# Separate queue and semaphores for the held-block loads, ring-only lane counting, and a reordered held list

A Trainium2 kernel in raw Bass, reviewed for correctness before it was run.

## The reference

~~~python
import numpy as np
import jax
import jax.numpy as jnp
def _softmax(x, axis=-1):
    return jax.nn.softmax(x, axis=axis)
def _gelu(x):
    return jax.nn.gelu(x, approximate=True)
def _silu(x):
    return jax.nn.silu(x)
def _sigmoid(x):
    return jax.nn.sigmoid(x)
def _layernorm(x, axis=-1, eps=1e-05):
    m = jnp.mean(x, axis=axis, keepdims=True)
    v = jnp.var(x, axis=axis, keepdims=True)
    return (x - m) / jnp.sqrt(v + eps)
def _scatter_add(tgt, idx, src, axis=0):
    return tgt.at[idx].add(src)
def _segment_sum(src, seg, n):
    return jax.ops.segment_sum(src, seg, n)
kernel_name = 'mk_adj_resnorm_d1_adj_r2_fc2b85'
def setup_inputs(seed: int=0):
    np.random.seed(seed)
    _w = jnp.asarray
    def _rec_inputs():
        import jax
        import jax.numpy as jnp
        _gk = jax.random.key(seed)
        x = -0.000929 + 1 * jax.random.normal(jax.random.fold_in(_gk, 1), (8192, 128), jnp.float32)
        _a = jax.random.bernoulli(jax.random.fold_in(_gk, 2), 0.000488281, (8192, 8192))
        _a = jnp.logical_or(_a, jnp.eye(8192, dtype=bool))
        _af = _a.astype(jnp.float32)
        _af = _af * jax.random.uniform(jax.random.fold_in(_gk, 3), (8192, 8192), jnp.float32, 0.05, 1)
        adj = _af
        return (x, adj)
    x, adj = _rec_inputs()
    def _L0_gnn_setup():
        import jax, jax.numpy as jnp
        import numpy as np
        N, D = (4096, 128)
        key = jax.random.key(seed)
        k1, k2 = jax.random.split(key)
        h = jax.random.normal(k1, (N, D), dtype=jnp.float32)
        adj = jax.random.uniform(k2, (N, N), dtype=jnp.float32)
        I = jnp.eye(N, dtype=jnp.float32)
        lambda_ = jnp.array(1.0, dtype=jnp.float32)
        return {'h': h, 'adj': adj, 'I': I, 'lambda_': lambda_}
    _L0_gnn_all = _L0_gnn_setup()
    _L0_gnn_in = {k: v for k, v in _L0_gnn_all.items() if k in ('lambda_',)}
    del _L0_gnn_all
    return {'x': x, 'adj': adj, 'L0_gnn_lambda_': _L0_gnn_in['lambda_']}
def reference(x, adj, L0_gnn_lambda_):
    import jax
    import jax.numpy as jnp
    def _L0_gnn_ref(h, adj, I, lambda_):
        import jax, jax.numpy as jnp
        import numpy as np
        N, D = (4096, 128)
        lambda_max = 1.0 + jax.nn.relu(lambda_)
        alpha = (2.0 * lambda_max - 2.0) / lambda_max
        beta = 2.0 / lambda_max
        Ak = alpha * I + beta * adj
        row_sum = Ak.sum(axis=1)
        d_inv_sqrt = jnp.power(row_sum, -0.5)
        d_inv_sqrt = jnp.where(jnp.isinf(d_inv_sqrt), 0.0, d_inv_sqrt)
        A = d_inv_sqrt[:, None] * Ak * d_inv_sqrt[None, :]
        return A @ h
    eye = jnp.eye(8192, dtype=adj.dtype)
    x = _layernorm(x + _L0_gnn_ref(x, adj, eye, L0_gnn_lambda_), axis=-1)
    return x
_drawn_inputs = setup_inputs
def setup_inputs(seed=0):
    import zlib
    import numpy as np
    out = dict(_drawn_inputs(seed))
    spreads = {}
    factors = {}
    for name, (base, spread) in spreads.items():
        noise = np.random.default_rng([zlib.crc32(name.encode()), seed]).standard_normal(out[name].shape)
        drawn = base * np.exp(spread * noise) if base else spread * noise
        out[name] = jnp.asarray(drawn.astype(out[name].dtype))
    for name, factor in factors.items():
        out[name] = (out[name] * factor).astype(out[name].dtype)
    return out
~~~

## The kernel before

This version passed the check below.

~~~python
from contextlib import ExitStack
import concourse.bass as bass
from concourse import mybir
ALU = mybir.AluOpType
ACT = mybir.ActivationFunctionType
AX = mybir.AxisListType
F32 = mybir.dt.float32
P = 128
K = 4
W = P * K
D = 128
EPS = 1e-5
BAND = 3
RING = 6
LANES = 4
BANKS = 4
TURN_LAG = 2
BEFORE_ROW = 2
MIXED = 4
SUMS = 2
def gnn_resnorm(nc, x, adj, lam, out):
    N = x.shape[0]
    NP = N // W
    LAST = NP - 1
    adj_rows = adj.rearrange("c r p f -> (c r p) f")
    x_rows = x.rearrange("(r p k) d -> (r p) (k d)", p=P, k=K)
    out_rows = out.rearrange("(r p k) d -> (r p) (k d)", p=P, k=K)
    class Step:
        def __init__(self, t, before):
            self.t = t
            self.held = [t] + [r for r in range(t - BAND, t) if r >= 0] if t >= 0 else []
            self.pairs = max(0, LAST - (t + 1 + BAND))
            self.tail = LAST - t - self.pairs
            self.again = max(0, t - BAND)
            self.width = 2 if t >= 0 else 1
            if before is None:
                self.load0 = self.ring0 = self.prod0 = self.sum0 = 0
            else:
                self.load0, self.ring0, self.prod0, self.sum0 = before.ends
            w, cols = self.width, self.width - 1
            self.load_tail = self.load0 + w * self.pairs
            self.ring_tail = self.ring0 + w * self.pairs
            self.load_again = self.load_tail + w * self.tail
            self.ring_again = self.ring_tail + cols * self.tail
            self.prod_pairs = self.prod0 + len(self.held)
            self.prod_tail = self.prod_pairs + cols * self.pairs
            self.prod_again = self.prod_tail + cols * self.tail
            self.sum_tail = self.sum0 + w * self.pairs
            self.sum_end = self.sum_tail + w * self.tail
            self.ends = (self.load_again + self.again, self.ring_again + self.again,
                         self.prod_again + self.again, self.sum_end)
            self.after_row = self.again - min(BEFORE_ROW, self.again)
    steps = []
    for t in range(-1, NP):
        steps.append(Step(t, steps[-1] if steps else None))
    final = steps[-1]
    def repeat(eng, count, unroll, body, first=0, apart=0):
        for s in range(first, first + apart):
            body(s, s, 0)
        first, count = first + apart, count - apart
        full = count // unroll
        if full >= 2:
            with eng.Fori(0, full) as i:
                for j in range(unroll):
                    body(i * unroll + (first + j), first + j, i)
        else:
            full = 0
        for s in range(first + full * unroll, first + count):
            body(s, s, 0)
    with ExitStack() as ctx:
        def sb(name, shape):
            return ctx.enter_context(nc.sbuf_tensor(name, shape, F32))
        def ps(name, shape):
            return ctx.enter_context(nc.psum_tensor(name, shape, F32))
        def sem(name):
            return ctx.enter_context(nc.semaphore(name))
        acc = sb("acc", [P, NP * W])
        part = sb("part", [P, NP * W])
        ring = sb("ring", [P, RING * K * W])
        held = sb("held", [P, (BAND + 1) * (BAND + 2) // 2 * K * W])
        block_sum = sb("block_sum", [P, SUMS * W])
        xin = sb("xin", [P, 2, W])
        y = sb("y", [P, 2, W])
        ones = sb("ones", [P, 1])
        neg_half = sb("neg_half", [P, K])
        ident = sb("ident", [P, P])
        lam_sb = sb("lam_sb", [P, 1])
        coef = sb("coef", [P, 8])
        alpha, beta = coef[:, 4:5], coef[:, 3:4]
        rs = sb("rs", [P, 5, K])
        d_all = sb("d_all", [P, NP * K])
        d_sq = sb("d_sq", [P, NP * K])
        own = sb("own", [P, NP * K])
        nbr = sb("nbr", [P, NP * K])
        stats = sb("stats", [P, 2, K, 6])
        mv = sb("mv", [P, 2, K, 2])
        rstd = sb("rstd", [P, 2, K])
        var_eps = sb("var_eps", [P, 2, K])
        shift = sb("shift", [P, 2, K])
        nmean = sb("nmean", [P, 2, K])
        prod = ps("prod", [P, BANKS * 512])
        row_ps = ps("row_ps", [P, 512])
        turned = ps("turned", [P, 2, 512])
        lane = [sem(f"load_lane{j}") for j in range(LANES)]
        ring_free = sem("ring_free")
        summed = sem("summed")
        part_added = sem("part_added")
        multiplied = sem("multiplied")
        gathered = sem("gathered")
        row_summed = sem("row_summed")
        pow_asked = sem("pow_asked")
        pow_done = sem("pow_done")
        y_ready = sem("y_ready")
        x_loaded = [sem(f"x_loaded{j}") for j in range(2)]
        lam_loaded = sem("lam_loaded")
        pool_set = sem("pool_set")
        ident_set = sem("ident_set")
        dve_chain = sem("dve_chain")
        pool_chain = sem("pool_chain")
        scales_ready = sem("scales_ready")
        xe_loaded = [sem(f"xe_loaded{j}") for j in range(2)]
        transposed = sem("transposed")
        nbr_scaled = sem("nbr_scaled")
        own_scaled = sem("own_scaled")
        stats_done = sem("stats_done")
        norm_ready = sem("norm_ready")
        normed = sem("normed")
        stored = [sem(f"stored{j}") for j in range(2)]
        def slot(q):
            return ring[:, bass.ds((q % RING) * (K * W), K * W)]
        def held_slot(r, c):
            d = c - r
            s = d * (d + 1) // 2 + c % (d + 1)
            return held[:, s * K * W:(s + 1) * K * W]
        def adj_block(c, r):
            return adj_rows[bass.ds((c * NP + r) * P, P), :]
        def bank(m):
            return prod[:, bass.ds((m % BANKS) * 512, 512)]
        def sum_buf(e):
            return block_sum[:, bass.ds((e % SUMS) * W, W)]
        def panel(t, r):
            return t[:, bass.ds(r * W, W)]
        def wait_load(eng, base, per, unroll, i, extra=0):
            value = base // LANES + 1 + extra + i * (per * unroll // LANES)
            if not isinstance(value, int) or value > 0:
                eng.wait_ge(lane[base % LANES], value * 16)
        def pair_unroll(w):
            return LANES // w
        def epilogue_rows():
            return final.held + list(range(final.again))
        def result(e):
            return out_buf[:, (e % 2) * W:(e % 2 + 1) * W]
        out_buf = held[:, 0:2 * W]
        own_x = held[:, 2 * W:4 * W]
        mixed = held[:, 4 * W:(4 + MIXED) * W]
        block = ctx.enter_context(nc.Block())
        @block.sync
        def _(sp):
            sp.dma_start(lam_sb[:, :], lam[0:1, 0:1].to_broadcast([P, 1])).then_inc(lam_loaded, 16)
            def load(dst, src, n, per, unroll, i):
                wait_load(sp, n, per, unroll, i, extra=-1)
                sp.dma_start(dst, src).then_inc(lane[n % LANES], 16)
            def load_ring(q, qbase, src, n, per, unroll, i):
                if qbase >= RING:
                    sp.wait_ge(ring_free, q - (RING - 1))
                load(slot(q), src, n, per, unroll, i)
            for st in steps:
                t, w = st.t, st.width
                u = pair_unroll(w)
                def pair(s, base, i):
                    n, q = st.load0 + w * base, st.ring0 + w * s
                    qb = st.ring0 + w * base
                    load_ring(q, qb, adj_block(LAST - s, t + 1), n, w, u, i)
                    if t >= 0:
                        load_ring(q + 1, qb + 1, adj_block(t, s + (t + 1)), n + 1, w, u, i)
                repeat(sp, st.pairs, u, pair, apart=RING if t < 0 else 0)
                for s in range(st.tail):
                    n, q = st.load_tail + w * s, st.ring_tail + s
                    c = LAST - st.pairs - s
                    if t >= 0 and s == 0:
                        sp.wait_ge(multiplied, st.prod_pairs)
                    load(held_slot(t + 1, c), adj_block(c, t + 1), n, 0, 0, 0)
                    if t >= 0:
                        load_ring(q, q, adj_block(t, t + 1 + st.pairs + s), n + 1, 0, 0, 0)
                def again(s, base, i):
                    load_ring(st.ring_again + s, st.ring_again + base, adj_block(t, s),
                              st.load_again + base, 1, LANES, i)
                repeat(sp, st.again, LANES, again)
        @block.tensor
        def _(pe):
            def product(rhs, m, mbase, t):
                if mbase >= BANKS:
                    pe.wait_ge(gathered, m - (BANKS - 1))
                for k in range(K):
                    mm = pe.matmul(bank(m), y[:, t % 2, k * D:(k + 1) * D], rhs[:, k * W:(k + 1) * W],
                                   start=(k == 0), stop=(k == K - 1))
                mm.then_inc(multiplied, 1)
            def row_sums(r, sums):
                pe.wait_ge(part_added, sums)
                for k in range(K):
                    mm = pe.matmul(row_ps[:, k:k + 1], part[:, r * W + k:(r + 1) * W:K], ones[:, :],
                                   start=True, stop=True)
                mm.then_inc(row_summed, 1)
            def turn(e):
                r = epilogue_rows()[e]
                pe.wait_ge(gathered, final.prod0 + e + 1)
                if e == 0:
                    pe.wait_ge(ident_set, 1)
                if e >= 2:
                    pe.wait_ge(nbr_scaled, e - 1)
                for k in range(K):
                    mm = pe.transpose(turned[:, e % 2, k * P:(k + 1) * P],
                                      acc[:, r * W + k:(r + 1) * W:K], ident[:, :])
                mm.then_inc(transposed, 1)
            pe.wait_ge(pool_set, 1)
            for st in steps:
                t, w = st.t, st.width
                u = pair_unroll(w)
                if t >= 0:
                    pe.wait_ge(y_ready, t + 1)
                    for j, r in enumerate(st.held):
                        product(held_slot(r, t), st.prod0 + j, st.prod0 + j, t)
                    def pair(s, base, i):
                        wait_load(pe, st.load0 + w * base + 1, w, u, i)
                        product(slot(st.ring0 + 1 + w * s), st.prod_pairs + s, st.prod_pairs + base, t)
                    repeat(pe, st.pairs, u, pair, apart=BANKS - 1 if t == 0 else 0)
                    for s in range(st.tail):
                        wait_load(pe, st.load_tail + w * s + 1, 0, 0, 0)
                        product(slot(st.ring_tail + s), st.prod_tail + s, st.prod_tail + s, t)
                if t == LAST:
                    break
                def again(s, base, i):
                    wait_load(pe, st.load_again + base, 1, LANES, i)
                    product(slot(st.ring_again + s), st.prod_again + s, st.prod_again + base, t)
                repeat(pe, st.again - st.after_row, LANES, again)
                row_sums(t + 1, st.sum_end)
                repeat(pe, st.after_row, LANES, again, first=st.again - st.after_row)
            for e in range(NP + TURN_LAG):
                if len(final.held) <= e < NP:
                    s = e - len(final.held)
                    wait_load(pe, final.load_again + s, 0, 0, 0)
                    product(slot(final.ring_again + s), final.prod0 + e, final.prod0 + e, LAST)
                if e >= len(final.held):
                    for f in range(e - TURN_LAG if e > len(final.held) else 0, e - TURN_LAG + 1):
                        turn(f)
        @block.vector
        def _(dve):
            link_count = [0]
            def link(ins):
                link_count[0] += 1
                ins.then_inc(dve_chain, 1)
                dve.wait_ge(dve_chain, link_count[0])
            link(nc.vector.memset(ones[:, :], 1.0))
            dve.wait_ge(lam_loaded, 16)
            link(nc.vector.tensor_scalar(coef[:, 0:1], lam_sb[:, :], 0.0, 1.0, ALU.max, ALU.add))
            link(nc.vector.reciprocal(coef[:, 1:2], coef[:, 0:1]))
            link(nc.vector.tensor_scalar(coef[:, 2:3], coef[:, 0:1], 2.0, -2.0, ALU.mult, ALU.add))
            link(nc.vector.tensor_scalar(beta, coef[:, 1:2], 2.0, None, ALU.mult))
            link(nc.vector.tensor_tensor(alpha, coef[:, 2:3], coef[:, 1:2], ALU.mult))
            dve.wait_ge(pool_set, 1)
            def block_sums(src, e, ebase, done=None):
                if ebase >= SUMS:
                    dve.wait_ge(part_added, e - (SUMS - 1))
                nc.vector.tensor_reduce(sum_buf(e), src.rearrange("p (k i) -> p i k", k=K), AX.X,
                                        ALU.add).then_inc(summed, 1)
            def free_slots(sums, count):
                dve.wait_ge(summed, sums)
                dve.sem_inc(ring_free, count)
            def gather(m, r):
                nc.vector.tensor_tensor(panel(acc, r), panel(acc, r), bank(m), ALU.add).then_inc(gathered, 1)
            def scale_x(r):
                dve.wait_ge(row_summed, r + 1)
                link(nc.vector.tensor_scalar(rs[:, 0, :], row_ps[:, 0:K], beta, alpha, ALU.mult, ALU.add))
                link(nc.vector.tensor_scalar(rs[:, 1, :], rs[:, 0, :], 0.0, None, ALU.is_equal))
                nc.vector.tensor_tensor(rs[:, 2, :], rs[:, 0, :], rs[:, 1, :], ALU.add).then_inc(pow_asked, 1)
                link(nc.vector.tensor_scalar(rs[:, 3, :], rs[:, 1, :], -1.0, 1.0, ALU.mult, ALU.add))
                dve.wait_ge(pow_done, r + 1)
                d = d_all[:, r * K:(r + 1) * K]
                link(nc.vector.tensor_tensor(d, rs[:, 4, :], rs[:, 3, :], ALU.mult))
                dve.wait_ge(x_loaded[r % 2], 16 * (r // 2 + 1))
                nc.vector.tensor_tensor(y[:, r % 2, :].rearrange("p (k d) -> p k d", k=K),
                                        xin[:, r % 2, :].rearrange("p (k d) -> p k d", k=K),
                                        d.unsqueeze(2).to_broadcast([P, K, D]), ALU.mult).then_inc(y_ready, 1)
            for st in steps[:-1]:
                t, w = st.t, st.width
                u = pair_unroll(w)
                for j, r in enumerate(st.held):
                    dve.wait_ge(multiplied, st.prod0 + j + 1)
                    gather(st.prod0 + j, r)
                def pair(s, base, i):
                    n, q, e = st.load0 + w * base, st.ring0 + w * s, st.sum0 + w * s
                    eb = st.sum0 + w * base
                    wait_load(dve, n, w, u, i)
                    block_sums(slot(q), e, eb)
                    if t >= 0:
                        wait_load(dve, n + 1, w, u, i)
                        block_sums(slot(q + 1), e + 1, eb + 1)
                        dve.wait_ge(multiplied, st.prod_pairs + s + 1)
                        free_slots(e + 2, 2)
                        gather(st.prod_pairs + s, s + (t + 1))
                    else:
                        free_slots(e + 1, 1)
                repeat(dve, st.pairs, u, pair, apart=SUMS if t < 0 else 0)
                for s in range(st.tail):
                    n, q, e = st.load_tail + w * s, st.ring_tail + s, st.sum_tail + w * s
                    c = LAST - st.pairs - s
                    wait_load(dve, n, 0, 0, 0)
                    block_sums(held_slot(t + 1, c), e, e)
                    if t >= 0:
                        wait_load(dve, n + 1, 0, 0, 0)
                        block_sums(slot(q), e + 1, e + 1)
                        dve.wait_ge(multiplied, st.prod_tail + s + 1)
                        free_slots(e + 2, 1)
                        gather(st.prod_tail + s, t + 1 + st.pairs + s)
                def again(s, base, i):
                    dve.wait_ge(multiplied, st.prod_again + s + 1)
                    dve.sem_inc(ring_free, 1)
                    gather(st.prod_again + s, s)
                repeat(dve, st.again - st.after_row, LANES, again)
                scale_x(t + 1)
                repeat(dve, st.after_row, LANES, again, first=st.again - st.after_row)
            dve.wait_ge(y_ready, NP)
            nc.vector.tensor_scalar(nbr[:, :], d_all[:, :], beta, None, ALU.mult)
            link(nc.vector.tensor_tensor(d_sq[:, :], d_all[:, :], d_all[:, :], ALU.mult))
            nc.vector.tensor_scalar(own[:, :], d_sq[:, :], alpha, 1.0, ALU.mult, ALU.add).then_inc(scales_ready, 1)
            def panel_stats(e):
                b = e % 2
                dve.wait_ge(nbr_scaled, e + 1)
                dve.wait_ge(own_scaled, e + 1)
                if e >= 2:
                    dve.wait_ge(norm_ready, e - 1)
                m = mixed[:, e % MIXED * W:(e % MIXED + 1) * W]
                link(nc.vector.tensor_tensor(m, m, own_x[:, b * W:(b + 1) * W], ALU.add))
                for k in range(K):
                    ins = nc.vector.bn_stats(stats[:, b, k, :], m[:, k * D:(k + 1) * D])
                link(ins)
                for k in range(K):
                    ins = nc.vector.bn_aggr(mv[:, b, k, :], stats[:, b, k, :])
                ins.then_inc(stats_done, 1)
            lag = TURN_LAG + 1
            for e in range(NP + lag):
                if e < NP:
                    dve.wait_ge(multiplied, final.prod0 + e + 1)
                    if e >= len(final.held):
                        dve.sem_inc(ring_free, 1)
                    gather(final.prod0 + e, epilogue_rows()[e])
                if e >= lag:
                    panel_stats(e - lag)
        @block.gpsimd
        def _(pool):
            link_count = [0]
            def link(ins):
                link_count[0] += 1
                ins.then_inc(pool_chain, 1)
                pool.wait_ge(pool_chain, link_count[0])
            nc.gpsimd.memset(part[:, :], 0.0)
            nc.gpsimd.memset(neg_half[:, :], -0.5)
            link(nc.gpsimd.memset(ident[:, :], 0.0))
            nc.gpsimd.affine_select(out=ident[:, :], in_=ident[:, :], compare_op=ALU.not_equal, fill=1.0,
                                    base=0, pattern=[[-1, P]], channel_multiplier=1).then_inc(ident_set, 1)
            nc.gpsimd.memset(acc[:, :], 0.0).then_inc(pool_set, 1)
            pool.wait_ge(pool_set, 1)
            def add_sums(e, ebase, r):
                pool.wait_ge(summed, e + 1)
                if ebase >= 1:
                    pool.wait_ge(part_added, e)
                nc.gpsimd.tensor_tensor(panel(part, r), panel(part, r), sum_buf(e),
                                        ALU.add).then_inc(part_added, 1)
            for st in steps[:-1]:
                t, w = st.t, st.width
                def pair(s, base, i):
                    e = st.sum0 + w * s
                    add_sums(e, st.sum0 + w * base, t + 1)
                    if t >= 0:
                        add_sums(e + 1, st.sum0 + w * base + 1, s + (t + 1))
                repeat(pool, st.pairs + st.tail, 2, pair, apart=1 if t < 0 else 0)
                pool.wait_ge(pow_asked, t + 2)
                nc.gpsimd.tensor_tensor(rs[:, 4, :], rs[:, 2, :], neg_half[:, :], ALU.pow).then_inc(pow_done, 1)
            def norm_scales(e):
                b = e % 2
                pool.wait_ge(stats_done, e + 1)
                if e >= 2:
                    pool.wait_ge(normed, e - 1)
                nc.gpsimd.tensor_scalar(nmean[:, b, :], mv[:, b, :, 0], -1.0, None, ALU.mult)
                link(nc.gpsimd.tensor_scalar(var_eps[:, b, :], mv[:, b, :, 1], EPS, None, ALU.add))
                link(nc.gpsimd.tensor_tensor(rstd[:, b, :], var_eps[:, b, :], neg_half[:, :], ALU.pow))
                nc.gpsimd.tensor_tensor(shift[:, b, :], nmean[:, b, :], rstd[:, b, :],
                                        ALU.mult).then_inc(norm_ready, 1)
            pool.wait_ge(scales_ready, 1)
            pool.wait_ge(multiplied, final.prod_pairs)
            for e in range(NP + 1):
                if e < NP:
                    r, b = epilogue_rows()[e], e % 2
                    pool.wait_ge(xe_loaded[b], 16 * (e // 2 + 1))
                    if e >= 2:
                        pool.wait_ge(stats_done, e - 1)
                    nc.gpsimd.tensor_tensor(
                        own_x[:, b * W:(b + 1) * W].rearrange("p (k d) -> p k d", k=K),
                        xin[:, b, :].rearrange("p (k d) -> p k d", k=K),
                        own[:, r * K:(r + 1) * K].unsqueeze(2).to_broadcast([P, K, D]),
                        ALU.mult).then_inc(own_scaled, 1)
                if e >= 1:
                    norm_scales(e - 1)
        @block.scalar
        def _(act):
            for r in range(NP):
                if r >= 2:
                    act.wait_ge(y_ready, r - 1)
                act.dma_start(xin[:, r % 2, :], x_rows[r * P:(r + 1) * P, :]).then_inc(x_loaded[r % 2], 16)
            def load_x(e):
                r = epilogue_rows()[e]
                if e >= 2:
                    act.wait_ge(own_scaled, e - 1)
                act.dma_start(xin[:, e % 2, :], x_rows[r * P:(r + 1) * P, :]).then_inc(xe_loaded[e % 2], 16)
            act.wait_ge(scales_ready, 1)
            load_x(0)
            act.wait_ge(multiplied, final.prod_pairs)
            for e in range(NP + 2):
                if e + 1 < NP:
                    load_x(e + 1)
                if e < NP:
                    r, b = epilogue_rows()[e], e % 2
                    act.wait_ge(transposed, e + 1)
                    m0 = e % MIXED * W
                    if e >= MIXED:
                        act.wait_ge(stats_done, e - MIXED + 1)
                    for k in range(K):
                        ins = nc.scalar.activation(mixed[:, m0 + k * D:m0 + (k + 1) * D],
                                                   turned[:, b, k * P:(k + 1) * P], ACT.Copy,
                                                   scale=nbr[:, r * K + k:r * K + k + 1])
                    ins.then_inc(nbr_scaled, 1)
                if e >= 2:
                    f, b = e - 2, e % 2
                    m0 = f % MIXED * W
                    act.wait_ge(norm_ready, f + 1)
                    if f >= 2:
                        act.wait_ge(stored[b], 16 * (f // 2))
                    for k in range(K):
                        ins = nc.scalar.activation(result(f)[:, k * D:(k + 1) * D],
                                                   mixed[:, m0 + k * D:m0 + (k + 1) * D], ACT.Identity,
                                                   bias=shift[:, b, k:k + 1], scale=rstd[:, b, k:k + 1])
                    ins.then_inc(normed, 1)
                    r = epilogue_rows()[f]
                    act.wait_ge(normed, f + 1)
                    act.dma_start(out_rows[r * P:(r + 1) * P, :], result(f)).then_inc(stored[b], 16)
            for j in range(2):
                act.wait_ge(stored[j], 16 * (NP // 2))
def kernel(x, adj, L0_gnn_lambda_):
    import numpy as np
    import concourse.bacc as bacc
    from concourse.bass_utils import run_bass_kernel_spmd
    x, adj, lam = np.asarray(x), np.asarray(adj), np.asarray(L0_gnn_lambda_)
    NP = x.shape[0] // W
    blocks = adj.reshape(NP, W, NP, P, K).transpose(2, 0, 3, 4, 1).reshape(NP, NP, P, K * W)
    arrays = {"x_dram": np.ascontiguousarray(x), "adj_dram": np.ascontiguousarray(blocks),
              "lam_dram": np.ascontiguousarray(lam.reshape(1, 1))}
    nc = bacc.Bacc("TRN2", target_bir_lowering=False, num_devices=1)
    args = [nc.dram_tensor(n, a.shape, mybir.dt.from_np(a.dtype), kind="ExternalInput").ap()
            for n, a in arrays.items()]
    out = nc.dram_tensor("out_dram", x.shape, F32, kind="ExternalOutput").ap()
    gnn_resnorm(nc, *args, out)
    r = run_bass_kernel_spmd(nc, [arrays], core_ids=[0])
    return r.results[0]["out_dram"]
~~~

## The change

The near-diagonal adjacency blocks kept in `held` move from the sync queue to the scalar queue, so that refilling them no longer blocks the streaming ring loads. Each diagonal distance gets its own completion semaphore, and the four lane semaphores count ring loads only. `Step.held` is now in ascending row order, so products free the held slots in the order the scalar queue refills them. Each refill waits for the one product that last used its slot, where the sync queue waited for the step's whole held group.

~~~diff
--- before.py
+++ after.py
@@ -27,29 +27,26 @@
     out_rows = out.rearrange("(r p k) d -> (r p) (k d)", p=P, k=K)
     class Step:
         def __init__(self, t, before):
             self.t = t
-            self.held = [t] + [r for r in range(t - BAND, t) if r >= 0] if t >= 0 else []
+            self.held = [r for r in range(t - BAND, t + 1) if r >= 0] if t >= 0 else []
             self.pairs = max(0, LAST - (t + 1 + BAND))
             self.tail = LAST - t - self.pairs
             self.again = max(0, t - BAND)
             self.width = 2 if t >= 0 else 1
             if before is None:
-                self.load0 = self.ring0 = self.prod0 = self.sum0 = 0
+                self.ring0 = self.prod0 = self.sum0 = 0
             else:
-                self.load0, self.ring0, self.prod0, self.sum0 = before.ends
+                self.ring0, self.prod0, self.sum0 = before.ends
             w, cols = self.width, self.width - 1
-            self.load_tail = self.load0 + w * self.pairs
             self.ring_tail = self.ring0 + w * self.pairs
-            self.load_again = self.load_tail + w * self.tail
             self.ring_again = self.ring_tail + cols * self.tail
             self.prod_pairs = self.prod0 + len(self.held)
             self.prod_tail = self.prod_pairs + cols * self.pairs
             self.prod_again = self.prod_tail + cols * self.tail
             self.sum_tail = self.sum0 + w * self.pairs
             self.sum_end = self.sum_tail + w * self.tail
-            self.ends = (self.load_again + self.again, self.ring_again + self.again,
-                         self.prod_again + self.again, self.sum_end)
+            self.ends = (self.ring_again + self.again, self.prod_again + self.again, self.sum_end)
             self.after_row = self.again - min(BEFORE_ROW, self.again)
     steps = []
     for t in range(-1, NP):
         steps.append(Step(t, steps[-1] if steps else None))
@@ -100,9 +97,10 @@
         nmean = sb("nmean", [P, 2, K])
         prod = ps("prod", [P, BANKS * 512])
         row_ps = ps("row_ps", [P, 512])
         turned = ps("turned", [P, 2, 512])
-        lane = [sem(f"load_lane{j}") for j in range(LANES)]
+        lane = [sem(f"ring_lane{j}") for j in range(LANES)]
+        held_loaded = [sem(f"held_loaded{d}") for d in range(BAND + 1)]
         ring_free = sem("ring_free")
         summed = sem("summed")
         part_added = sem("part_added")
         multiplied = sem("multiplied")
@@ -143,8 +141,10 @@
         def wait_load(eng, base, per, unroll, i, extra=0):
             value = base // LANES + 1 + extra + i * (per * unroll // LANES)
             if not isinstance(value, int) or value > 0:
                 eng.wait_ge(lane[base % LANES], value * 16)
+        def wait_held(eng, r, c):
+            eng.wait_ge(held_loaded[c - r], (r + 1) * 16)
         def pair_unroll(w):
             return LANES // w
         def epilogue_rows():
             return final.held + list(range(final.again))
@@ -156,36 +156,27 @@
         block = ctx.enter_context(nc.Block())
         @block.sync
         def _(sp):
             sp.dma_start(lam_sb[:, :], lam[0:1, 0:1].to_broadcast([P, 1])).then_inc(lam_loaded, 16)
-            def load(dst, src, n, per, unroll, i):
-                wait_load(sp, n, per, unroll, i, extra=-1)
-                sp.dma_start(dst, src).then_inc(lane[n % LANES], 16)
-            def load_ring(q, qbase, src, n, per, unroll, i):
+            def load(q, qbase, src, per, unroll, i):
                 if qbase >= RING:
                     sp.wait_ge(ring_free, q - (RING - 1))
-                load(slot(q), src, n, per, unroll, i)
+                wait_load(sp, qbase, per, unroll, i, extra=-1)
+                sp.dma_start(slot(q), src).then_inc(lane[qbase % LANES], 16)
             for st in steps:
                 t, w = st.t, st.width
                 u = pair_unroll(w)
                 def pair(s, base, i):
-                    n, q = st.load0 + w * base, st.ring0 + w * s
-                    qb = st.ring0 + w * base
-                    load_ring(q, qb, adj_block(LAST - s, t + 1), n, w, u, i)
+                    q, qb = st.ring0 + w * s, st.ring0 + w * base
+                    load(q, qb, adj_block(LAST - s, t + 1), w, u, i)
                     if t >= 0:
-                        load_ring(q + 1, qb + 1, adj_block(t, s + (t + 1)), n + 1, w, u, i)
+                        load(q + 1, qb + 1, adj_block(t, s + (t + 1)), w, u, i)
                 repeat(sp, st.pairs, u, pair, apart=RING if t < 0 else 0)
-                for s in range(st.tail):
-                    n, q = st.load_tail + w * s, st.ring_tail + s
-                    c = LAST - st.pairs - s
-                    if t >= 0 and s == 0:
-                        sp.wait_ge(multiplied, st.prod_pairs)
-                    load(held_slot(t + 1, c), adj_block(c, t + 1), n, 0, 0, 0)
-                    if t >= 0:
-                        load_ring(q, q, adj_block(t, t + 1 + st.pairs + s), n + 1, 0, 0, 0)
+                if t >= 0:
+                    for s in range(st.tail):
+                        load(st.ring_tail + s, st.ring_tail + s, adj_block(t, t + 1 + st.pairs + s), 0, 0, 0)
                 def again(s, base, i):
-                    load_ring(st.ring_again + s, st.ring_again + base, adj_block(t, s),
-                              st.load_again + base, 1, LANES, i)
+                    load(st.ring_again + s, st.ring_again + base, adj_block(t, s), 1, LANES, i)
                 repeat(sp, st.again, LANES, again)
         @block.tensor
         def _(pe):
             def product(rhs, m, mbase, t):
@@ -220,26 +211,26 @@
                     pe.wait_ge(y_ready, t + 1)
                     for j, r in enumerate(st.held):
                         product(held_slot(r, t), st.prod0 + j, st.prod0 + j, t)
                     def pair(s, base, i):
-                        wait_load(pe, st.load0 + w * base + 1, w, u, i)
+                        wait_load(pe, st.ring0 + w * base + 1, w, u, i)
                         product(slot(st.ring0 + 1 + w * s), st.prod_pairs + s, st.prod_pairs + base, t)
                     repeat(pe, st.pairs, u, pair, apart=BANKS - 1 if t == 0 else 0)
                     for s in range(st.tail):
-                        wait_load(pe, st.load_tail + w * s + 1, 0, 0, 0)
+                        wait_load(pe, st.ring_tail + s, 0, 0, 0)
                         product(slot(st.ring_tail + s), st.prod_tail + s, st.prod_tail + s, t)
                 if t == LAST:
                     break
                 def again(s, base, i):
-                    wait_load(pe, st.load_again + base, 1, LANES, i)
+                    wait_load(pe, st.ring_again + base, 1, LANES, i)
                     product(slot(st.ring_again + s), st.prod_again + s, st.prod_again + base, t)
                 repeat(pe, st.again - st.after_row, LANES, again)
                 row_sums(t + 1, st.sum_end)
                 repeat(pe, st.after_row, LANES, again, first=st.again - st.after_row)
             for e in range(NP + TURN_LAG):
                 if len(final.held) <= e < NP:
                     s = e - len(final.held)
-                    wait_load(pe, final.load_again + s, 0, 0, 0)
+                    wait_load(pe, final.ring_again + s, 0, 0, 0)
                     product(slot(final.ring_again + s), final.prod0 + e, final.prod0 + e, LAST)
                 if e >= len(final.held):
                     for f in range(e - TURN_LAG if e > len(final.held) else 0, e - TURN_LAG + 1):
                         turn(f)
@@ -287,28 +278,27 @@
                 for j, r in enumerate(st.held):
                     dve.wait_ge(multiplied, st.prod0 + j + 1)
                     gather(st.prod0 + j, r)
                 def pair(s, base, i):
-                    n, q, e = st.load0 + w * base, st.ring0 + w * s, st.sum0 + w * s
-                    eb = st.sum0 + w * base
-                    wait_load(dve, n, w, u, i)
+                    q, e = st.ring0 + w * s, st.sum0 + w * s
+                    qb, eb = st.ring0 + w * base, st.sum0 + w * base
+                    wait_load(dve, qb, w, u, i)
                     block_sums(slot(q), e, eb)
                     if t >= 0:
-                        wait_load(dve, n + 1, w, u, i)
+                        wait_load(dve, qb + 1, w, u, i)
                         block_sums(slot(q + 1), e + 1, eb + 1)
                         dve.wait_ge(multiplied, st.prod_pairs + s + 1)
                         free_slots(e + 2, 2)
                         gather(st.prod_pairs + s, s + (t + 1))
                     else:
                         free_slots(e + 1, 1)
                 repeat(dve, st.pairs, u, pair, apart=SUMS if t < 0 else 0)
                 for s in range(st.tail):
-                    n, q, e = st.load_tail + w * s, st.ring_tail + s, st.sum_tail + w * s
-                    c = LAST - st.pairs - s
-                    wait_load(dve, n, 0, 0, 0)
+                    q, e, c = st.ring_tail + s, st.sum_tail + w * s, LAST - st.pairs - s
+                    wait_held(dve, t + 1, c)
                     block_sums(held_slot(t + 1, c), e, e)
                     if t >= 0:
-                        wait_load(dve, n + 1, 0, 0, 0)
+                        wait_load(dve, q, 0, 0, 0)
                         block_sums(slot(q), e + 1, e + 1)
                         dve.wait_ge(multiplied, st.prod_tail + s + 1)
                         free_slots(e + 2, 1)
                         gather(st.prod_tail + s, t + 1 + st.pairs + s)
@@ -402,9 +392,18 @@
                 if e >= 1:
                     norm_scales(e - 1)
         @block.scalar
         def _(act):
-            for r in range(NP):
+            for st in steps[:-1]:
+                t, r = st.t, st.t + 1
+                for s in range(st.tail):
+                    c = LAST - st.pairs - s
+                    d = c - r
+                    if t >= d:
+                        act.wait_ge(multiplied, st.prod0 + st.held.index(t - d) + 1)
+                    if r >= 1:
+                        wait_held(act, r - 1, r - 1 + d)
+                    act.dma_start(held_slot(r, c), adj_block(c, r)).then_inc(held_loaded[d], 16)
                 if r >= 2:
                     act.wait_ge(y_ready, r - 1)
                 act.dma_start(xin[:, r % 2, :], x_rows[r * P:(r + 1) * P, :]).then_inc(x_loaded[r % 2], 16)
             def load_x(e):
~~~

## The check

The check is the build for the chip, then a run in the instruction-level simulator with its race detector on. The run must end, and the outputs must be finite and agree with the reference within bounds. The ways it can end:

A. it passes
B. a data race: two accesses to the same memory (SBUF, PSUM or DRAM) that nothing orders, a PSUM bank conflict among them
C. a semaphore race: a wait that different increments can meet, or an increment or clear that is not ordered with a wait and can change what the wait sees
D. deadlock or hang: instructions wait on each other for ever, whether the build finds the cycle, the simulator stops, or the run times out
E. NaN or inf turns up in an output or on the way
F. wrong values: finite, but they differ from the reference by more than the check allows
G. a read of memory that was never written or still holds another tile's data, or an access out of bounds
H. the build refuses the kernel: no space, an operand or instruction that the hardware rules do not allow, or a check of the builder such as low-precision accumulation
I. the chip stops the program with an error

## The review, before the run

Sizes: NP=16, LAST=15. Step t has `pairs`=max(0,11-t) (12 at t=-1), `tail`=4 up to t=11 and then 3, 2, 1, 0, and `again`=max(0,t-3).

**Held slot reuse (riskiest).** Distance d owns d+1 slots, chosen by `c % (d + 1)`. Loading (r, r+d) overwrites block (r-d-1, r-1), which is (t-d, t) with t=r-1. Its last reader is the step-t product of row t-d. The wait `st.prod0 + st.held.index(t - d) + 1` names exactly that product.
- At t=3, held=[0,1,2,3]. d=3 waits for product +1, d=2 for +2, d=1 for +3 and d=0 for +4.
- When t<d there is no wait. Then r≤d, and the d+1 slots are still being filled for the first time.
- At t=12 (r=13) d runs 2, 1, 0 and `index` finds rows 10, 11, 12 in [9..12].

The DVE sum of the old block is also ordered. `summed` leads to `part_added`, and PE waits for `st.sum_end` in `row_sums` before that product.

**held_loaded counts.** Distance d is loaded once per r, in order of r, so (r+1)*16 is the right threshold. `wait_held(act, r - 1, r - 1 + d)` allows one DMA in flight per semaphore, so no other load's increments can meet a wait. The totals are 16+15+14+13=58 loads, and DVE waits on every one. PE has no direct wait on held data. It inherits one from DVE's `wait_held` in step r-1, through `scale_x` and `y_ready`.

**Lane counts.** Ring index q uses lane q%4 with threshold (q//4+1)*16. Loops advance q by w*u=4 per trip and the value by one, for pairs (w=2,u=2) and again (1,4). At t=-1 no loop forms: six are peeled and the remaining six give `full`=1. `ring_tail` matches in SP, PE and DVE, and `ring_again` in SP and PE. At t=-1 the tail adds no ring entries (`cols`=0), SP skips it and DVE frees nothing there. The wait with `extra=-1` keeps one load in flight per lane. No use of `load0`, `load_tail` or `load_again` remains.

**Ring frees.** DVE increments `ring_free` in ring order: one per pair at t=-1, two per later pair, one per tail entry, one per again entry. SP waits for q-5. This still holds without held loads in SP's stream.

**Deadlock.** Scalar iteration r waits on its earlier held loads, on the held products of step r-1, and on `y_ready` r-1. Those products need y of panel r-1, hence x panel r-1 and held blocks of row r-1, both issued one iteration earlier. At r=1, the d=0 load waits for `multiplied`≥1, which needs only x panel 0 and row 0. The x panel 1 load follows, before `scale_x(1)` needs it. PE's held products do not depend on DVE's tail of the same step, so there is no cycle.

**Reordered held list.** PE, DVE and `epilogue_rows` all read `st.held`. From t=3 on, step t visits rows t-3..15 and then 0..t-4, sixteen products in all. Successive gathers into one `acc` panel are at least 15 products apart. The four-bank `gathered`/`multiplied` handshake orders anything four or more apart. Each row still adds columns in ascending t, so sums are unchanged. The final order is [12,13,14,15,0..11], and each row is complete after its final gather.

**Aliases of held.** `out_buf` and `own_x` fill slot 0, and `mixed` fills slot 1. Scalar and Pool wait for `final.prod_pairs`, which covers (15,15), now the last held product, and every earlier load and sum.

**Other.** PSUM use, `y` double buffering and `xin` reuse keep their waits. No SBUF is added. Four more semaphores stay below the 256 on the core, of which some are reserved. DMA from the scalar queue is legal, and every wait is for a full multiple of 16.

The place deserving least trust is the per-product refill wait on the scalar queue, because it relies on list order and on transitive ordering of the DVE reads. The numbers above close it.

A 93%, B 2%, C 1%, D 2%, E 0.3%, F 0.7%, G 0.4%, H 0.5%, I 0.1%.

Forecast: A

## The result

The version passed the check.

## An earlier try

An earlier version of this change failed with a semaphore race:

~~~text
SemaphoreRace: DVE (I-4532) waits for semaphore $107 held_loaded3 >= 16, which can be met by Activation (I-8063) (incremented it to 16) and also by Activation (I-8068) (incremented it to 32): on hardware the wait may pass after either.
~~~

From that version to this one:

~~~diff
--- before.py
+++ after.py
@@ -143,7 +143,7 @@
             if not isinstance(value, int) or value > 0:
                 eng.wait_ge(lane[base % LANES], value * 16)
         def wait_held(eng, r, c):
-            eng.wait_ge(held_loaded[c - r], 16 * (r + 1))
+            eng.wait_ge(held_loaded[c - r], (r + 1) * 16)
         def pair_unroll(w):
             return LANES // w
         def epilogue_rows():
@@ -400,6 +400,8 @@
                     d = c - r
                     if t >= d:
                         act.wait_ge(multiplied, st.prod0 + st.held.index(t - d) + 1)
+                    if r >= 1:
+                        wait_held(act, r - 1, r - 1 + d)
                     act.dma_start(held_slot(r, c), adj_block(c, r)).then_inc(held_loaded[d], 16)
                 if r >= 2:
                     act.wait_ge(y_ready, r - 1)
~~~

## Why

The version passed, and the earlier try decides the most delicate place. Apart from `16 * (r + 1)` rewritten as `(r + 1) * 16`, which has the same value, it lacked only these lines:

`if r >= 1:`
`    wait_held(act, r - 1, r - 1 + d)`

**One load in flight per semaphore.** Row r=0 loads c=3, 2, 1, 0, so distance 3 is block (0,3). Row r=1 has t=0 and loads block (1,4) on the same `held_loaded[3]`. The guard `if t >= d:` is false there (0 < 3), so without the added lines the scalar queue issued (1,4) with nothing ordering it after (0,3).

Those two loads raise the semaphore to 16 and to 32, the values in the message: "waits for semaphore $107 held_loaded3 >= 16, which can be met by Activation (I-8063) (incremented it to 16) and also by Activation (I-8068) (incremented it to 32)". The Trainium skill's "DMA: Bandwidth & Descriptors" page gives the mechanism. A load's 16 increments come from engines that finish separately, so two loads in flight can fill one count together. DVE could then sum a block that has not fully landed.

By the code, the added wait is essential only where t < d and r ≥ 1. That is r=1 for d=1, r=1 and 2 for d=2, and r=1, 2 and 3 for d=3. Elsewhere the `multiplied` wait already implies it. A product of step t=r-1 needs `y_ready`, which needs the row sums of panel r-1, which need all held blocks of row r-1. The wait cannot hang, because it waits on a load the same queue has already issued.

**Refilling a held slot.** Distance d has d+1 slots, so block (r, r+d) replaces block (t-d, t). `act.wait_ge(multiplied, st.prod0 + st.held.index(t - d) + 1)` names that block's last product. At t=3 the list is [0,1,2,3], and distances 3, 2, 1, 0 wait for counts +1, +2, +3, +4.

Fixed offsets kept from the former order would have broken it at t=14, whose only held load is (15,15). In that order d=0 was the first product, and waiting for +1 would let (15,15) overwrite slot 0 before product (14,14), now fourth. From t=1 to t=13 the d=1 load, queued ahead of d=0, would already wait for the last held product. That slip was not run.

**PE reads held blocks without a load wait.** DVE's `wait_held(dve, t + 1, c)` precedes `block_sums`. From there `summed` leads to Pool's `part_added`, and PE's `row_sums(t + 1, st.sum_end)` waits for that before any product reads the row's held blocks. The same chain orders DVE's read of the old block before the refill.

**Lane counts.** Held loads left the lane semaphores, so ring position alone now selects lane and threshold. SP uses `lane[qbase % LANES]`, PE derives the same numbers from `ring0`, `ring_tail` and `ring_again`, and DVE from `ring0` and `ring_tail`. Each loop trip advances the ring by four and the threshold by 16. A reader still counting held loads would wait on the wrong lane or value (not run).

**Epilogue aliases.** Block (15,15) sits in slot 0, under `out_buf` and `own_x`, and is now the last held product. Pool and the scalar queue wait for `final.prod_pairs`, which covers all four. A wait for only the first would no longer cover it (not run).

The evidence does not settle whether each of the six loads would have been reported separately, since the message names one pair. No run with the held loads on the scalar queue omits the `multiplied` wait or keeps the former list order.

## On a chip

The pass does not show actual DMA arrival times on a chip or any gain in time. The DMA skill page says that loads issued from the sync and scalar queues share the same 16 DMA engines. Correctness there rests on the code keeping one load in flight per held semaphore and waiting for full multiples of 16, which that page requires.

## The review in hindsight

The forecast was right. The deciding step was "`wait_held(act, r - 1, r - 1 + d)` allows one DMA in flight per semaphore, so no other load's increments can meet a wait"; the earlier try, without that line, failed on exactly this.

The review did not work out when the line is needed. It noted "When t<d there is no wait" only for slot reuse, where it is harmless, and did not say that those loads depend on the added wait for their semaphore counts.

Two remarks are inaccurate. "At t=-1 no loop forms" holds for the sync queue; DVE peels `SUMS`=2 blocks, and its remaining ten give `full`=2, a loop whose lanes and thresholds still agree. Also, the refill wait is said to rely "on list order". `st.held.index(t - d)` looks the position up, so the threshold would be right in the former order too. The new order makes the waits rise in the sequence in which the scalar queue issues its loads.

## What to carry to other kernels

When DMA loads move to another queue with their own semaphores, check for each semaphore on which a wait takes one load's count, not the total of the loads in flight, that a load is issued only after the previous load on it has fully landed. A wait that protects the destination buffer may be absent on the first fills, when nothing is being overwritten, yet the semaphore is already shared there. Count those first trips with real numbers: the earlier try failed between the first and second load on one semaphore, and waiting for the earlier load before issuing the next cleared it.
